# A change to a kernel

A Trainium2 kernel in raw Bass. Each change is traced through the code before it is run; then its result is given, and at the end why.

## The inputs

From the reference program:

~~~python
kernel_name = 'mk_seq_postln_d1_jaxref_r4_0c1eed'
~~~

The reference program's inputs, by name, type and shape:

~~~text
L0_attn_x: float32 [2, 2048, 256]
L0_attn_Wd: float32 [256, 256]
L0_attn_bd: float32 [256]
L0_attn_Wi: float32 [256, 256]
L0_attn_bi: float32 [256]
L0_attn_gamma: float32 [256]
L0_attn_beta: float32 [256]
L0_ffn_Wg: float32 [8, 256]
L0_ffn_routing_bias: float32 [8]
L0_ffn_W1: float32 [8, 682, 256]
L0_ffn_W2: float32 [8, 682, 256]
L0_ffn_W3: float32 [8, 256, 682]
L0_ffn_Ws1: float32 [682, 256]
L0_ffn_Ws2: float32 [682, 256]
L0_ffn_Ws3: float32 [256, 682]
~~~

## The kernel

This version passes the check below. Parts that the changes do not touch are left out, as marked.

~~~python
from contextlib import ExitStack
import numpy as np
import concourse.bass as bass
from concourse import mybir
P = 128
ALU = mybir.AluOpType
ACT = mybir.ActivationFunctionType
F32 = mybir.dt.float32
F16 = mybir.dt.float16
U32 = mybir.dt.uint32
AX_X = mybir.AxisListType.X
I32 = mybir.dt.int32
LN_EPS = 1e-5
TT = 512
JT = TT // P
TB = 256
JB = TB // P
XS = 16.0
WS = 64.0
def dims(H, D):
    full = H // P
    rem = H - full * P
    return full, rem, D // P
class Tally:
    def __init__(self, eng, sem, per_turn=0, turn=0, base=0):
        self.eng, self.sem, self.base, self.n = eng, sem, base + turn * per_turn, 0
    def add(self, ins):
        self.n += 1
        return ins.then_inc(self.sem, 1)
    def wait(self):
        self.eng.wait_ge(self.sem, self.base + self.n)
def build(nc, xT, x_tok, small, wpack, out):
    E1 = wpack.shape[0]
    E = E1 - 1
    K = 4
    N, D = x_tok.shape
    B = 2
    H = 682
    FC, REM, KD = dims(H, D)
    NC = FC + 1
    NT = N // P
    NSTEP = N // TT
    AHEAD = 3
    EARLY = NSTEP - AHEAD
    NS = N // TB
    S1 = 9
    S2 = NS - S1
    EXTRA = [0, 1, 2, 2, 2, 1, 1]
    NR = K * N // TB + E
    MW = KD * (2 * FC + 1) * P
    DW = NC * D
    HVS = 4
    SLOTS = 3
    GS = 4
    FIELD_BITS = 7
    FIELD = 1 << FIELD_BITS
    R2 = 64
    BIG = 32768.0
    OG, OB, OR, OC, OGW = 0, D, 2 * D, 2 * D + E, 2 * D + E + 4
    OW = OGW + KD * E
    SM = OW + 2 * KD * D
    NG = K * N // P + E
    assert small.shape[1] == SM and KD == 2 and B == 2 and JB == 2 and NG * P < BIG
    assert HVS == 4 and NC == 6
    assert NT < FIELD and NR < FIELD and (NG + 1) * FIELD ** 2 < 1 << 24
    assert len(EXTRA) == S2 and sum(EXTRA) == S1
    eo = nc.dram_tensor("rows_by_place", [NG * P, D], F32, kind="Internal").ap()
    xs = eo.bitcast(F16)
    ctx = ExitStack()
    with ctx:
        def sb(name, shape, dt):
            return ctx.enter_context(nc.sbuf_tensor(name, shape, dt))
        def sem(name):
            return ctx.enter_context(nc.semaphore(name))
        sm = sb("sm", [P, SM], F32)
        ident = sb("ident", [P, P], F32)
        tri = sb("tri", [P, P], F16)
        ones = sb("ones", [P, P], F16)
        zeros = sb("zeros", [P, D], F32)
        y = sb("y", [P, NT, D], F32)
        y_hl = sb("y_hl", [P, NT, 2, D], F16)
        work = sb("work", [P, 15, KD * TT], F32)
        def kt(n):
            return work[:, n, :].rearrange("p (k t) -> p k t", k=KD)
        def jd(n):
            return work[:, n, :].rearrange("p (j d) -> p j d", j=JT)
        xt, dec, inj, st, u, zr, yb = ([v(2 * n + b) for b in range(B)]
                                       for n, v in enumerate((kt, kt, kt, kt, jd, jd, jd)))
        yT = kt(14)
        hot = work[:, 10, :]
        hot2 = work[:, 11, :]
        SETW = (MW + DW) // (KD * TT) + 1
        assert 2 * SETW <= 10
        ident_h = sb("ident_h", [P, P], F16)
        neg_half = sb("neg_half", [P, JT], F32)
# ... lines 96 to 124 left out
        pad_at = sb("pad_at", [P, E], U32)
        stage = sb("stage", [P, MW + DW], F32)
        wshared = sb("wshared", [P, 2 * (MW + DW)], F16)
        def weight_set(flat):
            return (flat[:, 0:2 * MW].rearrange("p (s n) -> p s n", s=2),
                    flat[:, 2 * MW:2 * (MW + DW)].rearrange("p (s n) -> p s n", s=2))
        wa, w3 = zip(*[weight_set(f) for f in
                       [work[:, w * SETW:(w + 1) * SETW, :].rearrange("p n f -> p (n f)").bitcast(F16)
                        for w in range(2)] + [wshared]])
        SH = 2
        rows = sb("rows", [P, JB, 2 * D], F16)
        xb = sb("xb", [P, 2, KD, TB], F16)
        sil = sb("sil", [P, SLOTS, TB], F32)
        g32 = sb("g32", [P, SLOTS, TB], F32)
        g_hi = sb("g_hi", [P, NC, TB], F16)
        g_lo = sb("g_lo", [P, FC, TB], F16)
        eb = sb("eb", [P, JB, D], F32)
        back = sb("back", [P, GS, D], F32)
        low_room = back
        assert GS == JT
        nmv = sb("nmv", [P, 8, 2], F32)
        nv = sb("nv", [P, 8], F32)
        nr = sb("nr", [P, 8], F32)
        na = sb("na", [P, 8], F32)
        psA = ctx.enter_context(nc.psum_tensor("psA", [P, 4, 512], F32))
        psB = ctx.enter_context(nc.psum_tensor("psB", [P, 2, 512], F32))
        psC = ctx.enter_context(nc.psum_tensor("psC", [P, 2, 512], F32))
        PO = 0
        s_small = sem("s_small")
        s_passed = sem("s_passed")
        s_xt = [sem(f"s_xt{b}") for b in range(B)]
        s_xtok = [sem(f"s_xtok{b}") for b in range(B)]
        s_stage = sem("s_stage")
        s_id = sem("s_id")
        s_const = sem("s_const")
        s_pool = sem("s_pool")
        s_pool2 = sem("s_pool2")
        s_pool3 = sem("s_pool3")
        s_mm = sem("s_mm")
        s_mmfree = sem("s_mmfree")
        s_act = sem("s_act")
        s_dve = sem("s_dve")
        s_scan = sem("s_scan")
        s_st = sem("s_st")
        s_zfree = sem("s_zfree")
        s_mv1 = sem("s_mv1")
        s_mv2 = sem("s_mv2")
        s_rs1 = sem("s_rs1")
        s_rs2 = sem("s_rs2")
# ... lines 174 to 192 left out
        s_padat = sem("s_padat")
        s_wk = sem("s_wk")
        s_scat = [sem(f"s_scat{k}") for k in range(K)]
        s_pads = [sem(f"s_pads{n}") for n in range(2)]
        s_wset = sem("s_wset")
        s_wup = sem("s_wup")
        s_stfree = sem("s_stfree")
        s_rows = sem("s_rows")
        s_fill = sem("s_fill")
        s_xtr = sem("s_xtr")
        s_x = sem("s_x")
        s_hv = sem("s_hv")
        s_sil = sem("s_sil")
        s_g32 = sem("s_g32")
        s_ghi = sem("s_ghi")
        s_g = sem("s_g")
        s_w3 = sem("s_w3")
        s_of = sem("s_of")
        s_eb = sem("s_eb")
        s_eo = sem("s_eo")
        s_back = [sem(f"s_back{q}") for q in range(GS)]
        s_sum = sem("s_sum")
        s_fin = sem("s_fin")
        s_norm = sem("s_norm")
        s_out = sem("s_out")
        block = ctx.enter_context(nc.Block())
        gamma = sm[:, OG:OG + D]
        beta = sm[:, OB:OB + D]
        rb = sm[:, OR:OR + E]
        bd = sm[:, OC:OC + 2]
        bi = sm[:, OC + 2:OC + 4]
        wg = sm[:, OGW:OGW + KD * E]
        wdi = sm[:, OW:OW + 2 * KD * D].rearrange("p (w k e) -> p w k e", w=2, k=KD)
        NCONST = 13
        steps = range(NSTEP)
        def tok(s):
            return (s % B) * (N // B) + s // B * TT
        def counted(eng, sem_, value):
            eng.wait_ge(sem_, value)
            eng.sem_inc(s_passed, 1)
        def one(ap, t):
            return ap[:, bass.ds(t, 1), :].rearrange("p a d -> p (a d)")
        def expert_row(eng, e):
            word = eng.value_load(blocks[0:1, bass.ds(e, 1)], min_val=1, max_val=(NG + 1) * FIELD ** 2 - 1)
            groups = eng.snap(word & (FIELD - 1), min_val=1, max_val=NT)
            first = eng.snap((word >> FIELD_BITS) & (FIELD - 1), min_val=0, max_val=NR)
            group = eng.snap(word >> (2 * FIELD_BITS), min_val=0, max_val=NG)
            return eng.snap(groups >> 1), eng.snap(groups & 1), first, group
        def expert_blocks(eng, e, run):
            full, half, first, group = expert_row(eng, e)
            with eng.If(full > 0):
                with eng.Fori(0, full) as i:
                    run(TB, first + i, group + JB * i)
            after, last = eng.snap(first + full), eng.snap(group + JB * full)
            with eng.If(half > 0):
                run(P, after, last)
        def blocks_until(eng, e):
            full, half, first, _ = expert_row(eng, e)
            return eng.snap(eng.snap(first + full) + half)
        FINISH = [[S1 + i] + list(range(sum(EXTRA[:i]), sum(EXTRA[:i + 1]))) for i in range(S2)]
        def experts(eng, run, first=None):
            with eng.Fori(0, E // 2) as p:
                for w in range(2):
                    if first:
                        first(2 * p + w)
                    expert_blocks(eng, 2 * p + w, lambda T, b, group: run(w, T, b, group))
        @block.sync
        def _(sp):
            sp.dma_start(sm[:, :], small).then_inc(s_small, 16)
            spare = K * N
            def fill_spare():
                sp.wait_ge(s_const, NCONST)
                sp.dma_start(eo[spare:NG * P, :].rearrange("(n p) d -> p n d", p=P),
                             zeros[:, :].unsqueeze(1).to_broadcast([P, NG - spare // P, D])).then_inc(s_fill, 16)
            def load_shared(b, i):
                if not isinstance(b, int) or b > 0:
                    sp.wait_ge(s_xtr, b)
                sp.dma_start(rows[:, :, :], y_hl[:, bass.ds(JB * i, JB), :, :].rearrange("p j s d -> p j (s d)"))\
                    .then_inc(s_rows, 16)
            def load_turned(s):
                if s >= B:
                    sp.wait_ge(s_mm, 4 * (s - B) + 4)
                sp.dma_start(xt[s % B], xT[:, :, tok(s):tok(s) + TT]).then_inc(s_xt[s % B], 16)
            def load_residual(s):
                if s >= B:
                    sp.wait_ge(s_r, s - B + 1)
                sp.dma_start(u[s % B], x_tok[tok(s):tok(s) + TT, :].rearrange("(j p) d -> p j d", p=P))\
                    .then_inc(s_xtok[s % B], 16)
            load_turned(0)
            load_turned(1)
            load_residual(0)
            load_turned(2)
            load_residual(1)
            load_turned(3)
            for s in steps:
                if B <= s + 1 < NSTEP:
                    load_residual(s + 1)
                if s + AHEAD + 1 < NSTEP:
                    load_turned(s + AHEAD + 1)
                if s == 1:
                    fill_spare()
                if s == EARLY:
                    load_shared(0, 0)
            sp.wait_ge(s_hl, NSTEP)
            with sp.Fori(1, S1) as i:
                load_shared(i, i)
            sp.wait_ge(s_blocks, 1)
            def load_rows(T, b, group):
                sp.wait_ge(s_xtr, S1 + b)
                r0 = nc.s_assert_within(sp.snap(group * P), 0, (NG - T // P) * P)
                sp.dma_start(rows[:, 0:T // P, :], xs[bass.ds(r0, T), :].rearrange("(j p) d -> p j d", p=P))\
                    .then_inc(s_rows, 16)
            for e in range(E):
                if e < K:
                    sp.wait_ge(s_scat[e], 16 * NT)
                if e < 2:
                    sp.wait_ge(s_pads[e], 16 * (E - 1 if e else 1))
                expert_blocks(sp, e, load_rows)
            r = blocks_until(sp, E - 1)
            with sp.Fori(S1, NS) as i:
                load_shared(r + i, i)
        @block.gpsimd
        def _(pool):
# ... lines 316 to 336 left out
            pool.iota(iota_r[:, :], pattern=[[P, 1]], base=0, channel_multiplier=1,
                      allow_small_or_imprecise_dtypes=True).then_inc(s_const, 1)
            pool.sem_inc(s_of, 1)
            pool.sem_inc(s_g32, HVS)
            pool.sem_inc(s_g, SLOTS)
# ... lines 342 to 345 left out
            def rstd(mv, rs, mv_sem, s, rs_sem):
                pool.wait_ge(mv_sem, s + 1)
                t.add(pool.tensor_scalar(ve[:, :], mv[:, :, 1], 1.0, LN_EPS, ALU.mult, ALU.add))
                t.wait()
                t.add(pool.tensor_tensor(rs[:, :], ve[:, :], neg_half[:, :], ALU.pow))
                t.wait()
                pool.sem_inc(rs_sem, 1)
            def residual(s):
                b = s % B
                pool.wait_ge(s_twice, s + 1)
                pool.tensor_tensor(u[b], u[b], beta.unsqueeze(1).to_broadcast([P, JT, D]), ALU.add).then_inc(s_u, 1)
            def low_rows(s):
                b = s % B
                g0 = tok(s) // P
                pool.wait_ge(s_hi, s + 1)
                pool.wait_ge(s_scaled, s + 1)
                pool.tensor_tensor(y_hl[:, g0:g0 + JT, 1, :], low_room[:, :, :], y_hl[:, g0:g0 + JT, 0, :],
                                   ALU.subtract).then_inc(s_hl, 1)
            MP = MW // 4
            pieces = [(a * MP, MP) for a in range(4)] + [(MW, DW // 2), (MW + DW // 2, DW // 2)]
            def fetch(n):
                pool.dma_start(stage[:, :], wpack[n]).then_inc(s_stage, 16)
            def parts_of(w, a, m):
                return [(wa[w][:, i, a:a + m] if a < MW else w3[w][:, i, a - MW:a - MW + m]) for i in range(2)]
            def high_part(t, w, a, m):
                t.add(pool.tensor_scalar(parts_of(w, a, m)[0], stage[:, a:a + m], WS, 1.0, ALU.mult, ALU.mult))
                t.add(pool.tensor_scalar(stage[:, a:a + m], stage[:, a:a + m], WS, 1.0, ALU.mult, ALU.mult))
            def low_part(t, w, a, m):
                hi, lo = parts_of(w, a, m)
                full = m if a + m < MW + DW else m - D
                t.add(pool.tensor_tensor(lo[:, 0:full], stage[:, a:a + full], hi[:, 0:full], ALU.subtract))
                if full < m:
                    t.wait()
                    t.add(pool.tensor_tensor(lo[0:R2, full:m], stage[0:R2, a + full:a + m], hi[0:R2, full:m],
                                             ALU.subtract))
            residual(0)
            fetch(0)
            for s in steps:
                b = s % B
                rstd(mv1[b], rs1[b], s_mv1, s, s_rs1)
                if s + 1 < NSTEP:
                    residual(s + 1)
                if 1 <= s <= len(pieces):
                    if s == 1:
                        pool.wait_ge(s_stage, 16)
                    high_part(t, SH, *pieces[s - 1])
                rstd(mv2[b], rs2[b], s_mv2, s, s_rs2)
                if s:
                    low_rows(s - 1)
                if 1 <= s <= len(pieces):
                    low_part(t, SH, *pieces[s - 1])
                    if s == 4:
                        t.wait()
                        pool.sem_inc(s_wup, 1)
                    if s == len(pieces):
                        t.wait()
                        pool.sem_inc(s_wset, 1)
                        fetch(1)
            low_rows(NSTEP - 1)
            def convert(n, w):
                pool.wait_ge(s_stage, 16 * n + 16)
                t = Tally(pool, s_pool2, 3 * len(pieces) + 1, n - 1)
                for a, m in pieces:
                    high_part(t, w, a, m)
                t.wait()
                for a, m in pieces:
                    low_part(t, w, a, m)
                t.wait()
                pool.sem_inc(s_wset, 1)
# ... lines 415 to 426 left out
            for k in range(K):
                for n in range(NT):
                    pool.indirect_dma_start(
                        out=xs, out_offset=bass.IndirectOffsetOnAxis(ap=place[:, k, n:n + 1], axis=0),
                        in_=y_hl[:, n, :, :].rearrange("p s d -> p (s d)"), in_offset=None).then_inc(s_scat[k], 16)
                if k < 2:
                    if k == 0:
                        pool.wait_ge(s_padat, 1)
                    for e in ([0], range(1, E))[k]:
                        pool.indirect_dma_start(
                            out=xs, out_offset=bass.IndirectOffsetOnAxis(ap=pad_at[:, e:e + 1], axis=0),
                            in_=zeros[:, :].bitcast(F16), in_offset=None, bounds_check=NG * P - 1, oob_is_err=False)\
                            .then_inc(s_pads[k], 16)
                if k == 1:
                    convert(2, 1)
                    fetch(3)
            pool.wait_ge(s_blocks, 1)
            t3 = Tally(pool, s_pool3)
            turn = [0]
            def gather(k, n):
                q = turn[0] % GS
                if turn[0] >= GS:
                    pool.wait_ge(s_sum, turn[0] - GS + 1)
                pool.indirect_dma_start(
                    out=back[:, q, :], out_offset=None, in_=eo,
                    in_offset=bass.IndirectOffsetOnAxis(ap=place[:, k, n:n + 1], axis=0)).then_inc(s_back[q], 16)
                turn[0] += 1
            def add_rows(k, n, m):
                q = m % GS
                pool.wait_ge(s_back[q], 16 * (m // GS + 1))
                t3.add(pool.tensor_scalar(back[:, q, :], back[:, q, :], wk[:, n, k:k + 1], 1.0, ALU.mult, ALU.mult))
                t3.wait()
                pool.tensor_tensor(y[:, n, :], y[:, n, :], back[:, q, :], ALU.add).then_inc(s_sum, 1)
            def combine(k):
                order = list(range(NT)) if k < K - 1 else [n for pairs in FINISH for q in pairs
                                                           for n in range(q * JB, (q + 1) * JB)]
                for a, n in enumerate(order):
                    gather(k, n)
                    if a >= GS - 1:
                        add_rows(k, order[a - GS + 1], turn[0] - GS)
                for a in range(NT - GS + 1, NT):
                    add_rows(k, order[a], turn[0] - NT + a)
            pool.wait_ge(s_wk, 1)
            for e in range(E):
                done = blocks_until(pool, e)
                if e + 2 < E:
                    counted(pool, s_w3, done + S1)
                    convert(e + 3, e % 2)
                    if e + 4 <= E:
                        fetch(e + 4)
                if e >= E - K:
                    counted(pool, s_eo, done * 16 + 16)
                    combine(e - (E - K))
        @block.scalar
        def _(act):
            act.wait_ge(s_small, 16)
            def acts(s):
                b = s % B
                if s >= B:
                    act.wait_ge(s_scan, 2 * (s - B) + 2)
                for m in range(KD):
                    act.wait_ge(s_mm, 4 * s + 2 * m + 1)
                    act.activation(dec[b][:, m, :], psA[:, 2 * m, :], ACT.Sigmoid, bias=bd[:, m:m + 1])\
                        .then_inc(s_mmfree, 1)
                    act.wait_ge(s_mm, 4 * s + 2 * m + 2)
                    act.activation(inj[b][:, m, :], psA[:, 2 * m + 1, :], ACT.Identity, bias=bi[:, m:m + 1])\
                        .then_inc(s_mmfree, 1)
            def copies(s, rest=True):
                b = s % B
                g0 = tok(s) // P
                act.wait_ge(s_yb, s + 1)
                act.activation(y_hl[:, g0:g0 + JT, 0, :], yb[b], ACT.Copy, scale=XS).then_inc(s_hi, 1)
                if s:
                    act.wait_ge(s_hl, s)
                act.activation(low_room[:, :, :], yb[b], ACT.Copy, scale=XS).then_inc(s_scaled, 1)
                act.wait_ge(s_yt, s + 1)
                act.activation(yT, psC[:, :, :], ACT.Copy).then_inc(s_yT, 1)
                if rest:
                    copy_y(s)
            def copy_y(s):
                g0 = tok(s) // P
                act.activation(y[:, g0:g0 + JT, :], yb[s % B], ACT.Copy).then_inc(s_ycopy, 1)
            def twice(s):
                act.wait_ge(s_xtok[s % B], 16 * (s // B) + 16)
                act.activation(u[s % B], u[s % B], ACT.Copy, scale=2.0).then_inc(s_twice, 1)
            for s in range(AHEAD):
                acts(s)
                if s == 0:
                    twice(0)
            for s in steps:
# ... lines 517 to 520 left out
                if s + AHEAD < NSTEP:
                    acts(s + AHEAD)
            def ffn_block(g, T=TB, ahead=None, mid=None):
                def silu(c):
                    act.wait_ge(s_hv, NC * g + c + 1)
                    act.wait_ge(s_g32, NC * g + c + 1 - SLOTS + HVS)
                    n = P if c < FC else REM
                    r0 = 0 if c < FC else R2
                    act.activation(sil[r0:r0 + n, c % SLOTS, 0:T], psA[0:n, c % HVS, 0:T], ACT.Silu, scale=1.0 / (XS * WS)).then_inc(s_sil, 1)
                def high(c):
                    act.wait_ge(s_g32, NC * g + c + 1 + HVS)
                    n = P if c < FC else REM
                    act.activation(g_hi[0:n, c, 0:T], g32[0:n, c % SLOTS, 0:T], ACT.Copy).then_inc(s_ghi, 1)
                first = SLOTS if ahead else 1
                for c in range(first):
                    silu(c)
                if ahead:
                    ahead()
                for c in range(first, NC):
                    if ahead:
                        high(c - first)
                        silu(c)
                    else:
                        silu(c)
                        high(c - first)
                    if c == 2 and mid:
                        mid()
                for c in range(NC - first, NC):
                    high(c)
            def expert_rows(w, T, b, group):
                ffn_block(b + S1, T)
                act.wait_ge(s_w3, b + S1 + 1)
                act.wait_ge(s_eo, 16 * b + 16)
                J = T // P
                act.activation(eb[:, 0:J, :], psB[:, 0:J, 0:D], ACT.Copy).then_inc(s_of, 1)
                act.wait_ge(s_of, b + S1 + 2)
                r0 = nc.s_assert_within(act.snap(group * P), 0, (NG - J) * P)
                act.dma_start(eo[bass.ds(r0, T), :].rearrange("(j p) d -> p j d", p=P), eb[:, 0:J, :])\
                    .then_inc(s_eo, 16)
            ffn_block(0, ahead=lambda: copies(NSTEP - 1, rest=False))
            copy_y(NSTEP - 1)
            ffn_block(1)
            act.wait_ge(s_e4, 1)
            act.activation(ex[:, :, :], ex[:, :, :], ACT.Exp).then_inc(s_exp, 1)
            act.activation(nmv[:, 0, 0:2], bd, ACT.Silu).then_inc(s_act, 1)
            act.wait_ge(s_act, 1)
            with act.Fori(2, S1) as g:
                ffn_block(g)
            act.wait_ge(s_blocks, 1)
            experts(act, expert_rows)
            r = blocks_until(act, E - 1)
            stored = [0]
            def store(i):
                act.wait_ge(s_fin, i + 1)
                first, more = FINISH[i][0], FINISH[i][1:]
                for q, m in [(first, 1)] + ([(more[0], len(more))] if more else []):
                    act.dma_start(out[q * TB:(q + m) * TB, :].rearrange("(j p) d -> p j d", p=P),
                                  y[:, q * JB:(q + m) * JB, :]).then_inc(s_out, 16)
                    stored[0] += 1
            for i in range(S2):
                ffn_block(r + S1 + i, mid=(lambda: store(i - 1)) if i else None)
            store(S2 - 1)
            act.wait_ge(s_out, 16 * stored[0])
        @block.tensor
        def _(pe):
            pe.wait_ge(s_small, 16)
            pe.wait_ge(s_const, NCONST)
            def products(s, ms=range(KD)):
                b = s % B
                pe.wait_ge(s_xt[b], 16 * (s // B) + 16)
                for m in ms:
                    for w in range(2):
                        q = 2 * m + w
                        if s:
                            pe.wait_ge(s_mmfree, 4 * (s - 1) + q + 1)
                        for k in range(KD):
                            last = pe.matmul(psA[:, q, :], wdi[:, w, k, m * P:(m + 1) * P], xt[b][:, k, :],
                                             start=(k == 0), stop=(k == KD - 1))
                        last.then_inc(s_mm, 1)
            def states(s):
                b = s % B
                pe.wait_ge(s_scan, 2 * s + 2)
                for h in range(2):
                    if s:
                        pe.wait_ge(s_zfree, 2 * (s - 1) + h + 1)
                    for j in range(2):
                        for m in range(KD):
                            t0 = (2 * h + j) * P
                            last = pe.transpose(psB[:, h, j * D + m * P:j * D + (m + 1) * P],
                                                st[b][:, m, t0:t0 + P], ident[:, :])
                    last.then_inc(s_st, 1)
            def y_turned(s):
                b = s % B
                pe.wait_ge(s_yb, s + 1)
                if s:
                    pe.wait_ge(s_gev, s)
                for k in range(KD):
                    for j in range(JT):
                        last = pe.transpose(psC[:, k, j * P:(j + 1) * P], yb[b][:, j, k * P:(k + 1) * P], ident[:, :])
                last.then_inc(s_yt, 1)
            def gates(s):
                pe.wait_ge(s_yT, s + 1)
                for j in range(JT):
                    for k in range(KD):
                        last = pe.matmul(psC[:, 0, j * E:(j + 1) * E], yT[:, k, j * P:(j + 1) * P],
                                         wg[:, k * E:(k + 1) * E], start=(k == 0), stop=(k == KD - 1))
                last.then_inc(s_gate, 1)
            def ranks():
                pe.wait_ge(s_mask, 1)
                m = mask_h[:, :, :].rearrange("p t e -> p (t e)")
                pe.matmul(psC[:, 1, 0:NT * E], tri[:, :], m, start=True, stop=True)
                pe.matmul(psC[:, 1, NT * E:2 * NT * E], ones[:, :], m, start=True, stop=True).then_inc(s_rank, 1)
            def turn_rows(b, bank=psC[:, PO, :]):
                pe.wait_ge(s_rows, 16 * b + 16)
                turned = bank.bitcast(F16)
                for q in range(2 * KD):
                    for j in range(JB):
                        last = pe.transpose(turned[:, q * TB + j * P:q * TB + (j + 1) * P],
                                            rows[:, j, q * P:(q + 1) * P], ident_h[:, :])
                last.then_inc(s_xtr, 1)
            def up(w, g, chunks, T=TB, nxt=False):
                W = wa[w][:, :, :].rearrange("p s (k c n) -> p s k c n", k=KD, n=P)
                def side(dst, ci):
                    for k in range(KD):
                        for n, (ws, xs_) in enumerate([(0, 0), (0, 1), (1, 0)]):
                            last = pe.matmul(dst, W[:, ws, k, ci, :], xb[:, xs_, k, 0:T],
                                             start=(k == 0 and n == 0), stop=(k == KD - 1 and n == 2))
                    return last
                pe.wait_ge(s_x, g + 1)
                for c in chunks:
                    before = c - 4 if c >= 4 else (c + 4 if c + 4 < NC else c) - NC
                    pe.wait_ge(s_g32, NC * g + before + 1 + HVS)
                    last = side(psA[:, c % HVS, 0:T], 2 * c)
                    if c < FC:
                        last = side(psA[:, c % HVS, TB:TB + T], 2 * c + 1)
                    last.then_inc(s_hv, 1)
                    if c == 2 and nxt:
                        turn_rows(g + 1)
            def down(w, g, T=TB):
                W3 = w3[w][:, :, :].rearrange("p s (c d) -> p s c d", d=D)
                pe.wait_ge(s_of, g + 1)
                for c in range(NC):
                    pe.wait_ge(s_g, NC * g + c + 1 + SLOTS)
                    for j in range(T // P):
                        o = psB[:, j, 0:D]
                        if c < FC:
                            for n, (a, ws) in enumerate([(g_hi, 0), (g_hi, 1), (g_lo, 0)]):
                                pe.matmul(o, a[:, c, j * P:(j + 1) * P], W3[:, ws, c, :],
                                          start=(c == 0 and n == 0), stop=False)
                        else:
                            r = R2 + REM
                            for ws in range(2):
                                last = pe.matmul(o, g_hi[0:r, c, j * P:(j + 1) * P], W3[0:r, ws, c, :],
                                                 start=False, stop=(ws == 1))
                last.then_inc(s_w3, 1)
            def ffn_block(w, g, T=TB, nxt=True):
                up(w, g, range(NC), T, nxt)
                down(w, g, T)
# ... lines 679 to 707 left out
            turn_rows(1)
            ffn_block(SH, 1)
            ffn_block(SH, 2)
            ranks()
            with pe.Fori(3, S1) as g:
                ffn_block(SH, g)
            pe.wait_ge(s_blocks, 1)
            experts(pe, lambda w, T, b, group: ffn_block(w, b + S1, T),
                    first=lambda e: counted(pe, s_wset, e + 2))
            r = blocks_until(pe, E - 1)
            with pe.Fori(S1, NS - 1) as i:
                ffn_block(SH, r + i)
            ffn_block(SH, r + NS - 1, nxt=False)
        @block.vector
        def _(dve):
# ... lines 723 to 725 left out
            def scan(s, m):
                b = s % B
                dve.wait_ge(s_mmfree, 4 * s + 2 * m + 2)
                if m == 0 and s >= B:
                    dve.wait_ge(s_st, 2 * (s - B) + 2)
                if m == 0 and s:
                    t.wait()
                dve.tensor_tensor_scan(st[b][:, m, :], dec[b][:, m, :], inj[b][:, m, :], carry[:, b, m:m + 1],
                                       ALU.mult, ALU.add).then_inc(s_scan, 1)
                if m == KD - 1:
                    dve.wait_ge(s_scan, 2 * s + 2)
                    t.add(dve.tensor_copy(carry[:, b, :], st[b][:, :, TT - 1]))
            def first_norm(s):
# ... lines 739 to 745 left out
                for j in range(JT):
                    ins = dve.bn_aggr(mv1[b][:, j, :], stat[:, j, :])
                ins.then_inc(s_mv1, 1)
                dve.wait_ge(s_mv1, s + 1)
                for j in range(JT):
                    ins = dve.scalar_tensor_tensor(zr[b][:, j, :], psB[:, j // 2, (j % 2) * D:(j % 2 + 1) * D],
                                                   mv1[b][:, j, 0:1], gamma, ALU.subtract, ALU.mult)
                    if j % 2:
                        ins.then_inc(s_zfree, 1)
                if s + 2 < NSTEP:
                    scan(s + 2, 0)
# ... lines 757 to 759 left out
                for j in range(JT):
                    ins = dve.scalar_tensor_tensor(zr[b][:, j, :], zr[b][:, j, :], rs1[b][:, j:j + 1], u[b][:, j, :],
                                                   ALU.mult, ALU.add)
                ins.then_inc(s_r, 1)
                dve.wait_ge(s_r, s + 1)
                for j in range(JT):
# ... lines 766 to 768 left out
                for j in range(JT):
                    ins = dve.bn_aggr(mv2[b][:, j, :], stat[:, j, :])
                ins.then_inc(s_mv2, 1)
            def second_norm(s):
                b = s % B
                dve.wait_ge(s_rs2, s + 1)
                if s >= B:
                    dve.wait_ge(s_ycopy, s - B + 1)
                    dve.wait_ge(s_hl, s - B + 1)
                for j in range(JT):
                    ins = dve.tensor_scalar(yb[b][:, j, :], zr[b][:, j, :], mv2[b][:, j, 0:1], rs2[b][:, j:j + 1],
                                            ALU.subtract, ALU.mult)
                ins.then_inc(s_yb, 1)
            def logits(s):
                g0 = tok(s) // P
                dve.wait_ge(s_gate, s + 1)
                dve.tensor_tensor(gate[:, g0:g0 + JT, :], psC[:, 0, 0:JT * E].rearrange("p (t e) -> p t e", e=E),
                                  rb.unsqueeze(1).to_broadcast([P, JT, E]), ALU.add).then_inc(s_gev, 1)
            def te(ap):
                return ap.unsqueeze(1).to_broadcast([P, NT, E])
            ngroup, nfull, nblock, upto, b_upto, start, limit, tail = (cnt[:, n, :] for n in range(8))
            flat = "p e t -> p (e t)"
            def largest():
                dve.wait_ge(s_gev, NSTEP)
                for n in range(NT):
                    ins = dve.max(top[:, n, :], gate[:, n, :])
                t.add(ins)
                t.wait()
                dve.tensor_tensor(ex[:, :, :], gate[:, :, :], top[:, :, 0:1].to_broadcast([P, NT, E]), ALU.subtract)\
                    .then_inc(s_e4, 1)
            def choose():
                for n in range(NT):
                    ins = dve.max_index(topi[:, n, :], top[:, n, :], gate[:, n, :])
                t.add(ins)
                t.wait()
                t.add(dve.tensor_copy(topf[:, :, :], topi[:, :, 0:K]))
# ... lines 805 to 812 left out
            def count():
# ... lines 814 to 829 left out
                t.wait()
                t.add(dve.tensor_scalar(ngroup, cnt_i[:, 1, :], 1.0, None, ALU.max))
                t.wait()
                t.add(dve.tensor_tensor_scan(upto, one8[:, :], ngroup, 0.0, ALU.mult, ALU.add))
                t.add(dve.tensor_copy(cnt_i[:, 2, :], ngroup))
                t.wait()
                t.add(dve.tensor_tensor(start, upto, ngroup, ALU.subtract))
                t.add(dve.tensor_single_scalar(cnt_i[:, 1, :], cnt_i[:, 2, :], 1, ALU.logical_shift_right))
                t.wait()
                t.add(dve.tensor_copy(nfull, cnt_i[:, 1, :]))
                t.wait()
                t.add(dve.tensor_tensor(nblock, ngroup, nfull, ALU.subtract))
                t.wait()
                t.add(dve.tensor_tensor_scan(b_upto, one8[:, :], nblock, 0.0, ALU.mult, ALU.add))
                t.wait()
                t.add(dve.tensor_tensor(b_upto, b_upto, nblock, ALU.subtract))
                t.wait()
                t.add(dve.scalar_tensor_tensor(nblock, start, float(FIELD), b_upto, ALU.mult, ALU.add))
# ... lines 848 to 850 left out
            def places():
                t.add(dve.tensor_tensor(inc[:, :, :], inc[:, :, :], tot[:, :, :], ALU.subtract))
                t.add(dve.scalar_tensor_tensor(tail, start, float(P), cnt_i[:, 0, :], ALU.mult, ALU.add))
                t.wait()
# ... lines 855 to 864 left out
                for n in range(NT):
                    ins = dve.max(top[:, n, :], key[:, n, :])
                t.add(ins)
                t.wait()
                dve.tensor_scalar(place[:, :, :], top[:, :, 0:K].rearrange("p t k -> p k t"), -1.0, BIG,
                                  ALU.mult, ALU.add).then_inc(s_place, 1)
            def weights():
                t.add(dve.tensor_scalar(limit, upto, float(P), None, ALU.mult))
                t.add(dve.tensor_tensor(pad[:, :], tail, iota_r[:, :].to_broadcast([P, E]), ALU.add))
                t.wait()
                t.add(dve.tensor_scalar(pad[:, :], pad[:, :], 1.0 - P, None, ALU.add))
                t.wait()
                t.add(dve.tensor_tensor(pad2[:, :], pad[:, :], limit, ALU.is_ge))
# ... lines 878 to 890 left out
            def split_x(b, bank=psC[:, PO, :]):
                dve.wait_ge(s_xtr, b + 1)
                dve.tensor_copy(xb[:, :, :, :].rearrange("p s k t -> p (s k t)"), bank.bitcast(F16))\
                    .then_inc(s_x, 1)
            def ffn_block(g, T=TB, nxt=True):
                def gated(c):
                    dve.wait_ge(s_g, NC * g + c + 1)
                    dve.wait_ge(s_sil, NC * g + c + 1)
                    r0, n = (0, P) if c < FC else (R2, REM)
                    src = psA[:, c % HVS, TB:TB + T] if c < FC else psA[R2:R2 + REM, c % HVS, 0:T]
                    dve.scalar_tensor_tensor(g32[0:n, c % SLOTS, 0:T], src, 1.0 / (XS * WS),
                                             sil[r0:r0 + n, c % SLOTS, 0:T], ALU.mult, ALU.mult).then_inc(s_g32, 1)
                def low(c):
                    dve.wait_ge(s_ghi, NC * g + c + 1)
                    if c < FC:
                        dst, n = g_lo[:, c, 0:T], P
                    else:
                        dst, n = g_hi[R2:R2 + REM, c, 0:T], REM
                    dve.tensor_tensor(dst, g32[0:n, c % SLOTS, 0:T], g_hi[0:n, c, 0:T], ALU.subtract).then_inc(s_g, 1)
                for c in range(NC):
                    if c == NC - 1 and nxt:
                        dve.wait_ge(s_hv, NC * (g + 1))
                        split_x(g + 1)
                    gated(c)
                    if c:
                        low(c - 1)
                low(NC - 1)
            def add_shared(g, i):
                dve.wait_ge(s_w3, g + 1)
                for j in range(JB):
                    n = i * JB + j
                    ins = dve.scalar_tensor_tensor(one(y, n), psB[:, j, 0:D], 1.0 / WS, one(y, n), ALU.mult, ALU.add)
                ins.then_inc(s_of, 1)
            t = Tally(dve, s_dve)
            for s in range(2):
                for m in range(KD):
                    scan(s, m)
            for s in steps:
                first_norm(s)
                if s + 2 < NSTEP:
                    scan(s + 2, 1)
                if s == EARLY:
                    split_x(0, psA[:, HVS - 1, :])
                second_norm(s)
                if s:
                    logits(s - 1)
            ffn_block(0, nxt=False)
            logits(NSTEP - 1)
            split_x(1)
            add_shared(0, 0)
            t = Tally(dve, s_route)
            for g, part in enumerate((largest, choose, count, places, weights), start=1):
                part()
                ffn_block(g)
                add_shared(g, g)
            with dve.Fori(6, S1) as g:
                ffn_block(g)
                add_shared(g, g)
            dve.wait_ge(s_blocks, 1)
            experts(dve, lambda w, T, b, group: ffn_block(b + S1, T))
            r = blocks_until(dve, E - 1)
            t = Tally(dve, s_norm)
            def finish(pairs):
                groups = [one(y, q * JB + j) for q in pairs for j in range(JB)]
                m = len(groups)
                for j in range(m):
                    ins = dve.bn_stats(stat[:, j, :], groups[j])
                t.add(ins)
                t.wait()
                for j in range(m):
                    ins = dve.bn_aggr(nmv[:, j, :], stat[:, j, :])
                t.add(ins)
                t.wait()
                v, r_, a = nv[:, 0:m], nr[:, 0:m], na[:, 0:m]
                t.add(dve.tensor_scalar(v, nmv[:, 0:m, 1], LN_EPS, None, ALU.add))
                t.wait()
                t.add(dve.tensor_single_scalar(a.bitcast(I32), v.bitcast(I32), 1, ALU.logical_shift_right))
                t.wait()
                t.add(dve.tensor_scalar(r_.bitcast(I32), a.bitcast(I32), -1.0, float(0x5f3759df), ALU.mult, ALU.add))
                for _ in range(3):
                    t.wait()
                    t.add(dve.tensor_tensor(a, r_, r_, ALU.mult))
                    t.wait()
                    t.add(dve.scalar_tensor_tensor(a, a, -0.5, v, ALU.mult, ALU.mult))
                    t.wait()
                    t.add(dve.scalar_tensor_tensor(r_, a, 1.5, r_, ALU.add, ALU.mult))
                t.wait()
                for j in range(m):
                    ins = dve.tensor_scalar(groups[j], groups[j], nmv[:, j, 0:1], nr[:, j:j + 1],
                                            ALU.subtract, ALU.mult)
                ins.then_inc(s_fin, 1)
            summed = (K - 1) * NT
            for i in range(S2):
                g = r + S1 + i
                ffn_block(g, nxt=i < S2 - 1)
                summed += JB * len(FINISH[i])
                dve.wait_ge(s_sum, summed)
                add_shared(g, S1 + i)
                counted(dve, s_of, g + 2)
                finish(FINISH[i])
def pack(a):
    x = np.asarray(a["L0_attn_x"])
    B, T, D = x.shape
    x_tok = np.ascontiguousarray(x.reshape(B * T, D))
    xT = np.ascontiguousarray(x_tok.T.reshape(D // P, P, B * T).transpose(1, 0, 2))
    def cols(v):
        return np.asarray(v).reshape(D // P, P).T
    def rows(m):
        m = np.asarray(m)
        return m.reshape(D // P, P, -1).transpose(1, 0, 2).reshape(P, -1)
    small = np.concatenate(
        [np.broadcast_to(np.asarray(a[f"L0_attn_{n}"])[None], (P, D)) for n in ("gamma", "beta")]
        + [np.broadcast_to(np.asarray(a["L0_ffn_routing_bias"])[None], (P, a["L0_ffn_routing_bias"].shape[0]))]
        + [cols(a["L0_attn_bd"]), cols(a["L0_attn_bi"]), rows(np.asarray(a["L0_ffn_Wg"]).T)]
        + [rows(a["L0_attn_Wd"]), rows(a["L0_attn_Wi"])], axis=1)
    W1 = np.concatenate([np.asarray(a["L0_ffn_Ws1"])[None], np.asarray(a["L0_ffn_W1"])])
    W2 = np.concatenate([np.asarray(a["L0_ffn_Ws2"])[None], np.asarray(a["L0_ffn_W2"])])
    W3 = np.concatenate([np.asarray(a["L0_ffn_Ws3"])[None], np.asarray(a["L0_ffn_W3"])])
    E1, H, _ = W1.shape
    FC, REM, KD = dims(H, D)
    up = np.zeros((E1, P, KD, 2 * FC + 1, P), W1.dtype)
    for n, w in enumerate((W1, W2)):
        wt = w.transpose(0, 2, 1).reshape(E1, KD, P, H).transpose(0, 2, 1, 3)
        up[:, :, :, n:2 * FC:2, :] = wt[..., :FC * P].reshape(E1, P, KD, FC, P)
        up[:, :, :, 2 * FC, n * 64:n * 64 + REM] = wt[..., FC * P:]
    down = np.zeros((E1, P, FC + 1, D), W3.dtype)
    w3t = W3.transpose(0, 2, 1)
    down[:, :, :FC] = w3t[:, :FC * P].reshape(E1, FC, P, D).transpose(0, 2, 1, 3)
    for n in range(2):
        down[:, n * 64:n * 64 + REM, FC] = w3t[:, FC * P:]
    wpack = np.concatenate([up.reshape(E1, P, -1), down.reshape(E1, P, -1)], axis=2)
    return {"xT": xT, "x_tok": x_tok, "small": np.ascontiguousarray(small), "wpack": np.ascontiguousarray(wpack)}
def kernel(**inputs):
    import concourse.bacc as bacc
    from concourse.bass_utils import run_bass_kernel_spmd
    arrays = pack(inputs)
    nc = bacc.Bacc("TRN2", target_bir_lowering=False, num_devices=1)
    args = [nc.dram_tensor(n, v.shape, mybir.dt.from_np(v.dtype), kind="ExternalInput").ap()
            for n, v in arrays.items()]
    out = nc.dram_tensor("out", arrays["x_tok"].shape, F32, kind="ExternalOutput").ap()
    build(nc, *args, out)
    r = run_bass_kernel_spmd(nc, [arrays], core_ids=[0])
    return r.results[0]["out"].reshape(inputs["L0_attn_x"].shape)
~~~

## The check

Each version is built for the chip and then run in the instruction-level simulator with its race detector on. The run must end, and the outputs must be finite and agree with the reference within bounds. A version can fail by a data race, a semaphore race, a deadlock, NaN or inf, wrong values, a read of memory that it has not written, or a refusal by the build. The simulator fills memory that was never written with NaN and refuses most reads of bytes that still belong to an earlier tile.

## Change 1, to the kernel above

~~~diff
--- before.py
+++ after.py
@@ -45,7 +45,6 @@
     NS = N // TB
     S1 = 9
     S2 = NS - S1
-    EXTRA = [0, 1, 2, 2, 2, 1, 1]
     NR = K * N // TB + E
     MW = KD * (2 * FC + 1) * P
     DW = NC * D
@@ -63,7 +62,9 @@
     assert small.shape[1] == SM and KD == 2 and B == 2 and JB == 2 and NG * P < BIG
     assert HVS == 4 and NC == 6
     assert NT < FIELD and NR < FIELD and (NG + 1) * FIELD ** 2 < 1 << 24
-    assert len(EXTRA) == S2 and sum(EXTRA) == S1
+    OWN = [[], [0, 1], [2], [3], [4], [5], [6]]
+    EXTRA = [0, 2, 1, 3, 1, 2, 0]
+    assert len(EXTRA) == S2 and sum(EXTRA) == S1 and sorted(sum(OWN, [])) == list(range(S2))
     eo = nc.dram_tensor("rows_by_place", [NG * P, D], F32, kind="Internal").ap()
     xs = eo.bitcast(F16)
     ctx = ExitStack()
@@ -146,6 +147,7 @@
         nv = sb("nv", [P, 8], F32)
         nr = sb("nr", [P, 8], F32)
         na = sb("na", [P, 8], F32)
+        nb = sb("nb", [P, 8], F32)
         psA = ctx.enter_context(nc.psum_tensor("psA", [P, 4, 512], F32))
         psB = ctx.enter_context(nc.psum_tensor("psB", [P, 2, 512], F32))
         psC = ctx.enter_context(nc.psum_tensor("psC", [P, 2, 512], F32))
@@ -214,6 +216,7 @@
         s_sum = sem("s_sum")
         s_fin = sem("s_fin")
         s_norm = sem("s_norm")
+        s_normed = sem("s_normed")
         s_out = sem("s_out")
         block = ctx.enter_context(nc.Block())
         gamma = sm[:, OG:OG + D]
@@ -249,7 +252,12 @@
         def blocks_until(eng, e):
             full, half, first, _ = expert_row(eng, e)
             return eng.snap(eng.snap(first + full) + half)
-        FINISH = [[S1 + i] + list(range(sum(EXTRA[:i]), sum(EXTRA[:i + 1]))) for i in range(S2)]
+        FINISH = [[S1 + q for q in OWN[i]] + list(range(sum(EXTRA[:i]), sum(EXTRA[:i + 1]))) for i in range(S2)]
+        LOTS = [i for i in range(S2) if FINISH[i]]
+        ORDER = []
+        for i in range(S2):
+            ORDER += [q for q in dict.fromkeys([S1 + i] + FINISH[i]) if q not in ORDER]
+        assert sorted(ORDER) == list(range(NS))
         def experts(eng, run, first=None):
             with eng.Fori(0, E // 2) as p:
                 for w in range(2):
@@ -458,8 +466,7 @@
                 t3.wait()
                 pool.tensor_tensor(y[:, n, :], y[:, n, :], back[:, q, :], ALU.add).then_inc(s_sum, 1)
             def combine(k):
-                order = list(range(NT)) if k < K - 1 else [n for pairs in FINISH for q in pairs
-                                                           for n in range(q * JB, (q + 1) * JB)]
+                order = list(range(NT)) if k < K - 1 else [n for q in ORDER for n in range(q * JB, (q + 1) * JB)]
                 for a, n in enumerate(order):
                     gather(k, n)
                     if a >= GS - 1:
@@ -570,16 +577,23 @@
             experts(act, expert_rows)
             r = blocks_until(act, E - 1)
             stored = [0]
-            def store(i):
-                act.wait_ge(s_fin, i + 1)
-                first, more = FINISH[i][0], FINISH[i][1:]
-                for q, m in [(first, 1)] + ([(more[0], len(more))] if more else []):
-                    act.dma_start(out[q * TB:(q + m) * TB, :].rearrange("(j p) d -> p j d", p=P),
-                                  y[:, q * JB:(q + m) * JB, :]).then_inc(s_out, 16)
-                    stored[0] += 1
+            def store(lot):
+                act.wait_ge(s_fin, lot + 1)
+                pairs = FINISH[LOTS[lot]]
+                for a, n in enumerate([q * JB + j for q in pairs for j in range(JB)]):
+                    ins = act.activation(y[:, n, :], y[:, n, :], ACT.Identity, scale=nr[:, a:a + 1], bias=nb[:, a:a + 1])
+                ins.then_inc(s_normed, 1)
+                act.wait_ge(s_normed, lot + 1)
+                own = [q for q in pairs if q >= S1]
+                for run in [own, [q for q in pairs if q < S1]]:
+                    if run:
+                        q, m = run[0], len(run)
+                        act.dma_start(out[q * TB:(q + m) * TB, :].rearrange("(j p) d -> p j d", p=P),
+                                      y[:, q * JB:(q + m) * JB, :]).then_inc(s_out, 16)
+                        stored[0] += 1
             for i in range(S2):
-                ffn_block(r + S1 + i, mid=(lambda: store(i - 1)) if i else None)
-            store(S2 - 1)
+                ffn_block(r + S1 + i, mid=(lambda: store(LOTS.index(i - 1))) if i - 1 in LOTS else None)
+            store(len(LOTS) - 1)
             act.wait_ge(s_out, 16 * stored[0])
         @block.tensor
         def _(pe):
@@ -950,9 +964,11 @@
             experts(dve, lambda w, T, b, group: ffn_block(b + S1, T))
             r = blocks_until(dve, E - 1)
             t = Tally(dve, s_norm)
-            def finish(pairs):
-                groups = [one(y, q * JB + j) for q in pairs for j in range(JB)]
+            def finish(lot, pairs):
+                groups = [y[:, q * JB + j, :] for q in pairs for j in range(JB)]
                 m = len(groups)
+                if lot:
+                    dve.wait_ge(s_normed, lot)
                 for j in range(m):
                     ins = dve.bn_stats(stat[:, j, :], groups[j])
                 t.add(ins)
@@ -961,7 +977,7 @@
                     ins = dve.bn_aggr(nmv[:, j, :], stat[:, j, :])
                 t.add(ins)
                 t.wait()
-                v, r_, a = nv[:, 0:m], nr[:, 0:m], na[:, 0:m]
+                v, r_, a, mean = nv[:, 0:m], nr[:, 0:m], na[:, 0:m], nmv[:, 0:m, 0]
                 t.add(dve.tensor_scalar(v, nmv[:, 0:m, 1], LN_EPS, None, ALU.add))
                 t.wait()
                 t.add(dve.tensor_single_scalar(a.bitcast(I32), v.bitcast(I32), 1, ALU.logical_shift_right))
@@ -975,19 +991,17 @@
                     t.wait()
                     t.add(dve.scalar_tensor_tensor(r_, a, 1.5, r_, ALU.add, ALU.mult))
                 t.wait()
-                for j in range(m):
-                    ins = dve.tensor_scalar(groups[j], groups[j], nmv[:, j, 0:1], nr[:, j:j + 1],
-                                            ALU.subtract, ALU.mult)
-                ins.then_inc(s_fin, 1)
+                dve.scalar_tensor_tensor(nb[:, 0:m], mean, -1.0, r_, ALU.mult, ALU.mult).then_inc(s_fin, 1)
             summed = (K - 1) * NT
             for i in range(S2):
                 g = r + S1 + i
                 ffn_block(g, nxt=i < S2 - 1)
-                summed += JB * len(FINISH[i])
-                dve.wait_ge(s_sum, summed)
+                dve.wait_ge(s_sum, summed + JB * (ORDER.index(S1 + i) + 1))
                 add_shared(g, S1 + i)
-                counted(dve, s_of, g + 2)
-                finish(FINISH[i])
+                if i in LOTS:
+                    dve.wait_ge(s_sum, summed + JB * (max(ORDER.index(q) for q in FINISH[i]) + 1))
+                    counted(dve, s_of, g + 2)
+                    finish(LOTS.index(i), FINISH[i])
 def pack(a):
     x = np.asarray(a["L0_attn_x"])
     B, T, D = x.shape
~~~

### Trace

1. The hunks in order.
   - `EXTRA` leaves its old place.
   - `OWN` and a new `EXTRA = [0, 2, 1, 3, 1, 2, 0]` appear, with a longer assert.
   - `nb`, SBUF [P, 8] F32, is added.
   - Semaphore `s_normed` is added.
   - `FINISH` is rebuilt; `LOTS` and `ORDER` are new.
   - `combine(K-1)` walks `ORDER`.
   - ACT `store(lot)` now normalises `y` in place with `nr` and `nb`, then sends DMAs.
   - The ACT final loop calls `store` only after steps in `LOTS`.
   - `finish(lot, pairs)` indexes `y` directly and waits on `s_normed`.
   - `mean` is a view of `nmv`.
   - The DVE normalisation loop is replaced by one write of `nb` carrying `s_fin`.
   - The final DVE loop splits its `s_sum` wait and makes `counted` and `finish` conditional.

2. Build-time lists. `len(EXTRA) == S2` makes S2 = 7, and NS = S1 + S2 = 16, so N = 4096, NT = 32, NSTEP = 8. `sum(EXTRA)` is 0+2+1+3+1+2+0 = 9 = S1. `OWN` flattens to 0..6. FINISH is: 0: []; 1: [9,10,0,1]; 2: [11,2]; 3: [12,3,4,5]; 4: [13,6]; 5: [14,7,8]; 6: [15]. LOTS = [1,2,3,4,5,6].

3. `ORDER`: step 0 gives 9; step 1 takes [10,9,10,0,1] through `dict.fromkeys`, drops 9 and gives 10,0,1; then 11,2; 12,3,4,5; 13,6; 14,7,8; 15. That is 16 distinct pairs, so the assert holds. The Pool order is 32 groups, the same number as before, so the `turn` arithmetic in `combine` keeps its values: gathers 96..127, last `s_sum` 128.

4. Does any lot overrun the statistics buffers? The largest lots (`FINISH[1]` and `FINISH[3]`) have 4 pairs, so m = 8. `nmv` is [P, 8, 2]; `nv`, `nr`, `na`, `nb` are [P, 8], filled exactly. `stat` is declared in left-out lines 96 to 124. The old largest lot was 3 pairs, which used `stat[:, 5, :]`, so at least 6 rows exist. Whether rows 6 and 7 exist is not printed. The neighbours sized 8 are all consistent with it, but this stays an unseen line on which no failure is rested.

5. Are the `s_sum` waits strong enough? Base `summed` = 3·32 = 96 and it no longer grows.
   - i = 0: `ORDER.index(9)` = 0, wait 98. Pair 9's two groups are the first two of combine(3), so they are complete before `add_shared(g, 9)`.
   - i = 1: index(10) = 1, wait 100; then for the lot max index 3, wait 104, which covers 9,10,0,1.
   - i = 3: index(12) = 6, wait 110; lot max index 9 (pair 5), wait 116.
   - i = 6: index(15) = 15, wait 128, exactly the total.
   Every wait covers a prefix of the Pool order, and only the Pool raises `s_sum`. These values are reachable and exact.

6. Could DVE read `y` before its own shared add? `add_shared(g, S1+i)` raises `s_of` once; the running count after block g is 1 + (g+1) = g+2, and `counted(dve, s_of, g + 2)` precedes `finish`. At i = 0 this wait is skipped, but nothing reads pair 9 there. At i = 1 the wait g+2 for the next g includes the step-0 increment, so pair 9 is covered as well as 10. Pairs 0..8 had their shared parts added in the earlier `add_shared(g, g)` calls, which the later cumulative `s_of` value also includes.

7. The removal of `counted` at i = 0 also removes one `s_passed` increment. No printed line waits on `s_passed`. PE's `down` still waits `s_of >= g + 1` by its own line, so `psB` reuse after step 0 does not depend on the skipped wait.

8. The new `nb` instruction: `scalar_tensor_tensor(nb[:, 0:m], mean, -1.0, r_, ALU.mult, ALU.mult)` gives −mean·r. `mean` is `nmv[:, 0:m, 0]`, a [P, m] view with step 2; all operands are F32, SBUF and start at partition 0. The Trainium skill (VectorE page) warns that a same-engine read straight after a write needs a wait. The last Newton write to `r_` is under `t.add`, and the kept `t.wait()` stands directly before the new line. `nmv` was waited on earlier too. RAW closed.

9. Handing over to ACT. `s_fin` rides on the `nb` write, issued after DVE has waited for `nr`. Thus `act.wait_ge(s_fin, lot + 1)` orders `nb`, `nr`, the `bn_stats` reads of `y` (waited for through `t`) and, through the DVE's waits on `s_sum` and `s_of`, the Pool and DVE writes of `y`. ACT's in-place write of `y` therefore has no unordered partner: the Pool is by then working only on pairs later in `ORDER`.

10. Does the next lot overwrite `nr` or `nb` under ACT? `finish` with lot ≥ 1 waits `s_normed >= lot` before any statistic. Lot 1 needs 1, which `store(0)` supplies with its last activation. Earlier activations of the same store are covered since the ScalarE queue is strict FIFO per the Trainium skill's PSUM page and the increment sits on the last. The first write of `nr` in lot 1 comes well after that wait, so the WAR is ordered.

11. Can that wait close a cycle? Lot 0 finishes on DVE at i = 1. ACT's `store(0)` runs in the `mid` of i = 2 (`LOTS.index(1)` = 0), at c = 2, waiting `s_fin >= 1`, already on the way from DVE's previous step. DVE reaches `finish(1)` only after its `ffn_block` of i = 2, by which time ACT must have passed c = 2. In the middle, i = 4: ACT runs `store(2)`, DVE's lot 3 waits `s_normed >= 3`. Last: i = 6 has `mid` = store(4), DVE's lot 5 waits 5, then `store(5)` follows the loop and waits `s_fin >= 6`. At i = 1, `0 in LOTS` is false and `mid` is None. The lambda reads `i` within its own trip, so late binding does no harm. The Pool's `combine(3)` needs nothing from `store`, so DVE's sums always arrive. No cycle.

12. Activation operands: `Identity` with `scale=nr[:, a:a+1]` and `bias=nb[:, a:a+1]`, both [P, 1] F32. The skill's ScalarE page states `func(scale * in + bias)` and allows per-partition pointers for both. The index `a` enumerates q·JB + j in the same nesting as `groups` in `finish`, so row a matches its group. The value is r·y − mean·r, algebraically the old (y − mean)·r, with only fp32 rounding between.

13. Stores: `act.wait_ge(s_normed, lot + 1)` precedes the DMAs, and one increment per store makes the count exact. The runs are contiguous: [9,10] and [0,1]; [11],[2]; [12],[3,4,5]; [13],[6]; [14],[7,8]; [15]. All 16 pairs go out once, in 11 DMAs; the final wait is 176 = 16·`stored[0]`. Nothing writes `y` after its DMA.

14. Space: `nb` adds 32 bytes per partition; the total cannot be formed with lines left out, and growth is small. One more semaphore is added among roughly 75.

15. Weighing: the riskiest new access is ACT's in-place read and write of `y` with `nr` and `nb` shared across lots. It is closed by `act.wait_ge(s_fin, lot + 1)` on one side and `dve.wait_ge(s_normed, lot)` on the other. The unprinted size of `stat` against m = 8 is the remaining doubt. No printed line leads to a failure, so the forecast is a pass.

Verdict before the run: it passes the check (chance of passing: 88 in 100).

### Result

The version passed the check.

## Why change 1 passed

A near version failed with a data race:

~~~text
RaceCondition: Single-core race (core 0)
READ(y) without proper synchronization with prior op WRITE(y) which is Pool instruction #694, but this READ is only synchronized with Pool instructions through #691.
Prior Instruction I-2650 :  PL TensorTensor wait:S[s_pool3]>=101 out=[dt.float32@y_set+5120:[[8192, 128], [1, 256]]] in=[dt.float32@y_set+5120:[[8192, 128], [1, 256]], dt.float32@back_set:[[1024, 128], [1, 256]]] op=AluOpType.add  update:S[s_sum]++1
[cut]
~~~

From that version to this one:

~~~diff
--- before.py
+++ after.py
@@ -257,5 +257,6 @@
         ORDER = []
         for i in range(S2):
-            ORDER += [q for q in [S1 + i] + FINISH[i] if q not in ORDER]
+            ORDER += [q for q in dict.fromkeys([S1 + i] + FINISH[i]) if q not in ORDER]
+        assert sorted(ORDER) == list(range(NS))
         def experts(eng, run, first=None):
             with eng.Fori(0, E // 2) as p:
~~~

The risk sits in the coupling of `ORDER` to the waits. `combine` walks `ORDER`, and DVE waits for `summed + JB * (ORDER.index(S1 + i) + 1)`. That count covers a pair only if the pair stands in `ORDER` once. `dict.fromkeys` ensures it, and `assert sorted(ORDER) == list(range(NS))` checks it.

In the near version the test `q not in ORDER` runs before `+=` takes effect. At i = 1 the list [10, 9, 10, 0, 1] therefore leaves 10, 10, 0, 1. The Pool's groups in the last `combine` begin 18, 19, 20, 21, 20, 21. DVE's wait at i = 1 is 96 + 4 = 100, which covers only the first 20 and 21.

The message fits. With 256 elements per group, `y_set+5120` is group 20, in pair 10. `s_pool3` at 101 is the 101st scaled row, whose add is the 101st and uses slot 0 of `back`. The unordered reader is likely `add_shared` at i = 1; the message is cut before naming it.

With unique entries `ORDER` has 16 pairs, and the waits run from 98 to 128, the Pool's total. The other new sharing, ACT's use of `nr` and `nb`, is held by `act.wait_ge(s_fin, lot + 1)` and `dve.wait_ge(s_normed, lot)`.

On a chip. No chip run of this version is shown, and a pass in the simulator leaves that open.

The trace in hindsight. Steps 3 and 5 decide it: step 3 applies `dict.fromkeys` to [10, 9, 10, 0, 1] and counts 16 distinct pairs; step 5 shows each DVE wait covering a prefix of the Pool's order (98, 100, 104, 110, 116, 128 recomputed). Step 15 ranks the `nr`/`nb` hand-over as riskiest, while the near run broke at the order list, which step 3 had closed.

Step 4 left the size of `stat` open because its declaration is left out; the pass settles that eight rows are usable in the simulator. Step 14 rested on a guess for the semaphore count, and the built version settles that space and semaphores sufficed.

To carry over. When a wait count is computed with `index()` on the list another engine walks, check by hand that the list holds each item once, noting that a comprehension testing `not in ORDER` inside `ORDER +=` does not see its own new entries.
